# A change to a kernel

A Trainium2 kernel in raw Bass. Each change is traced through the code before it is run; then its result is given, and at the end why.

## The inputs

From the reference program:

~~~python
kernel_name = 'mk_gnn_resnorm_d2_gnn_r8_46cb7a'
~~~

The reference program's inputs, by name, type and shape:

~~~text
x: float32 [6250, 256]
src: int32 [106250]
dst: int32 [106250]
L0_gnn_hyperedge_attr: float32 [1250, 256]
L0_gnn_W: float32 [256, 256]
L0_gnn_att: float32 [1, 8, 64]
L1_gnn_W_gc: float32 [256, 256]
L1_gnn_b_gc: float32 [256]
L1_gnn_W_res: float32 [256, 256]
L1_gnn_b_res: float32 [256]
L1_gnn_Wg: float32 [256, 64]
L1_gnn_bg: float32 [64]
L1_gnn_w1: float32 [64, 256, 512]
L1_gnn_b1: float32 [64, 512]
L1_gnn_w2: float32 [64, 512, 256]
L1_gnn_b2: float32 [64, 256]
L1_gnn_gamma: float32 [256]
L1_gnn_beta: float32 [256]
~~~

## The kernel

This version passes the check below. Parts that the changes do not touch are left out, as marked.

~~~python
from contextlib import ExitStack
import concourse.bass as bass
from concourse import mybir
F32 = mybir.dt.float32
F16 = mybir.dt.float16
BF16 = mybir.dt.bfloat16
I32 = mybir.dt.int32
I16 = mybir.dt.int16
ALU = mybir.AluOpType
ACT = mybir.ActivationFunctionType
X = mybir.AxisListType.X
P = 128
NODES, FEAT = 6250, 256
NTILE = -(-NODES // P)
# ... lines 15 to 22 left out
NT = -(-2 * (EDGES // PAIR + NTILE) // 16) * 16
NTM = 4 * P
HEADS, CH = 8, 32
HYPER = 1250
# ... lines 27 to 29 left out
BANK = 512
# ... lines 31 to 41 left out
        self.eng, self.sem, self.base, self.n = eng, sem, 0, 0
# ... lines 43 to 57 left out
        self.sem, self.total = sem, 0
# ... lines 59 to 89 left out
def phase_rank(nc, k):
    with ExitStack() as ctx:
        sb = lambda n, s, d: ctx.enter_context(nc.sbuf_tensor(n, s, d))
        ps = lambda n, s, d: ctx.enter_context(nc.psum_tensor(n, s, d))
        sem = k.sem
# ... lines 95 to 141 left out
        block = ctx.enter_context(nc.Block())
# ... lines 143 to 146 left out
        def _(sp):
            sp.wait_ge(s_kset, 1)
            for j, e in enumerate((k.src, k.dst)):
                sp.dma_start(key[:, j, 0:EFULL], e[0:P * EFULL].rearrange("(p t) -> p t", t=EFULL)).then_inc(s_keys, 16)
                sp.dma_start(key[0:EREST, j, EFULL:EFULL + 1], e[P * EFULL:EDGES].rearrange("(p t) -> p t", t=1)).then_inc(s_keys, 16)
            sp.wait_ge(s_fillr, 1)
            sp.dma_start(k.SS.rearrange("(p t) c -> p t c", p=P), fill[:, :, :]).then_inc(s_fill, 16)
            sp.wait_ge(s_tabs, 1)
            for j in range(3):
                sp.dma_start(k.tab[j, :].rearrange("(p t) -> p t", p=P), tabi[:, j, :]).then_inc(s_out, 16)
            sp.wait_ge(s_out, stored)
# ... lines 158 to 185 left out
        def _(act):
            act.wait_ge(s_const, 8)
            act.activation(upper16[:, :], k.upper[:, :], ACT.Copy).then_inc(s_u16, 1)
# ... lines 189 to 276 left out
def phase_project(nc, k):
    with ExitStack() as ctx:
        sb = lambda n, s, d: ctx.enter_context(nc.sbuf_tensor(n, s, d))
        ps = lambda n, s, d: ctx.enter_context(nc.psum_tensor(n, s, d))
        sem = k.sem
# ... lines 282 to 284 left out
        xT = sb("xT", [P, 2, 2, P], F32)
# ... lines 286 to 288 left out
        pT = ps("pT", [P, 2, 2, P], F32)
        pX = ps("pX", [P, 2, BANK], F32)
        pC = ps("pC", [P, BANK], F32)
        s_w = sem("w_loaded")
# ... lines 293 to 297 left out
        s_mm = sem("projected")
# ... lines 299 to 303 left out
        idle = k.idle
        block = ctx.enter_context(nc.Block())
        @block.sync
        def _(sp):
# ... lines 308 to 316 left out
            for c in range(HCH):
                t = NTILE + c
                rows = min(P, HYPER - c * P)
# ... lines 320 to 327 left out
        def _(pool):
            scatter = k.sources.on(pool)
            scatter.columns(0, ECOLS)
            scatter.finish()
# ... lines 332 to 353 left out
        def _(pe):
            pe.wait_ge(s_w, 32)
            def transpose(u, loaded):
                pe.wait_ge(s_x[u], loaded)
                pe.sem_inc(idle["pe"], 1)
                for c in range(2):
                    last = pe.transpose(pT[:, u, c, :], xin[:, u, c * P:(c + 1) * P], k.ident[:, :])
                last.then_inc(s_tr, 1)
            def project(t, u):
# ... lines 363 to 368 left out
                last.then_inc(s_mm, 1)
# ... lines 370 to 386 left out
        def _(dve):
            o = k.order.on(dve)
            dve.memset(xin[:, :, :], 0.0).then_inc(s_xz, 1)
            dve.wait_ge(s_w, 32)
            def logits(dst, rows, n, half):
                w = attb[:, :, half * CH:(half + 1) * CH].unsqueeze(1).to_broadcast([P, n, HEADS, CH])
                pv = prod[:, 0:n * FEAT].rearrange("p (i h c) -> p i h c", h=HEADS, c=CH)
                o(dve.tensor_tensor(pv, rows.rearrange("p i (h c) -> p i h c", c=CH), w, ALU.mult))
                o(dve.tensor_reduce(dst, pv, X, ALU.add))
            for r in range(NTILE // 7):
                dve.wait_ge(s_cp, 7 * r + 9)
                logits(k.a[:, 7 * r:7 * r + 7, :], k.big1[:, 7 * r:7 * r + 7, :], 7, 0)
            for r in range(2):
                dve.wait_ge(s_cp, NTILE + 5 * r + 7)
                logits(k.bE[:, 5 * r:5 * r + 5, :], eh[:, 5 * r:5 * r + 5, :], 5, 1)
            dve.sem_inc(s_b, 1)
def phase_count(nc, k):
    with ExitStack() as ctx:
        sb = lambda n, s, d: ctx.enter_context(nc.sbuf_tensor(n, s, d))
        sem = k.sem
        Q, U = 4, 4
# ... lines 408 to 417 left out
        s_in, loaded = k.inputs(32)
# ... lines 419 to 421 left out
        s_mm = sem("counted")
# ... lines 423 to 432 left out
        idle = k.idle
        block = ctx.enter_context(nc.Block())
        @block.sync
        def _(sp):
            sp.dma_start(edges[:, :, :], k.SS.rearrange("(p t) c -> p t c", p=P)).then_inc(s_in, 16)
            sp.dma_start(tab[:, :], k.tab[0:1, :]).then_inc(s_in, 16)
            sp.wait_ge(s_z, 7)
            sp.dma_start(k.DS.rearrange("(p t) c -> p t c", p=P), fill[:, :, :]).then_inc(s_fill, 16)
            sp.wait_ge(s_in, loaded)
            with sp.Fori(0, NT // Q) as i:
                for q in range(Q // 2):
                    bucket = sp.value_load(tab[0:1, bass.ds(i * (Q // 2) + q, 1)], min_val=0, max_val=NTILE)
                    sp.wait_ge(s_evac, bucket + 1)
                    sp.sem_inc(s_go, 1)
# ... lines 447 to 470 left out
        def _(dve):
# ... lines 472 to 478 left out
            dve.wait_ge(s_in, loaded)
# ... lines 480 to 489 left out
        def _(pe):
# ... lines 491 to 493 left out
            last.then_inc(s_mm, 1)
            pe.wait_ge(s_mm, 1)
            pe.sem_inc(s_used, U)
            with pe.Fori(0, NT // (U * Q)) as i:
                for u in range(U):
                    n = i * U + u
                    for q in range(Q):
# ... lines 501 to 507 left out
                        last.then_inc(s_mm, 1)
                    pe.wait_ge(s_mm, n * Q + Q + 1)
                    pe.sem_inc(s_used, 1)
        @block.scalar
        def _(act):
            act.sem_inc(s_evac, 1)
            act.wait_ge(s_z, 7)
            act.wait_ge(s_in, loaded)
            def snapshot(b, u):
                ends = act.value_load(k.ends[0:1, bass.ds(b, 1)], min_val=1, max_val=NT)
                act.wait_ge(s_mm, ends + 1)
# ... lines 519 to 521 left out
                act.activation(snap[:, u, :], run[:, 0:HC], ACT.Copy, accum_out=k.degrun[:, bass.ds(b, 1)]).then_inc(s_snap, 1)
                act.wait_ge(s_snap, b + 1)
                act.sem_inc(s_evac, 1)
            def logs(b, u, joined):
                act.wait_ge(s_diff, b + 1)
                act.sem_inc(idle["act"], 1)
                act.activation(lc[:, u, :], lc[:, u, :], ACT.Ln, bias=tiny[:, 0:1]).then_inc(s_ln, 1)
# ... lines 529 to 532 left out
                act.activation(none[:, u, :], lc[:, u, :], ACT.Relu, bias=tiny[:, 1:2], scale=-1e28).then_inc(s_ln, 1)
                act.wait_ge(s_ln, b * 2 + 2)
                act.sem_inc(idle["act"], 1)
                act.activation(lc[:, u, :], lc[:, u, :], ACT.Copy, scale=-1.0).then_inc(s_neg, 1)
                act.wait_ge(s_neg, b + 1)
                act.sem_inc(idle["act"], 1)
                act.dma_start(k.LC[bass.ds(b, 1), :, :].rearrange("a p n -> (a p) n"), lc[:, u, :]).then_inc(s_LC[u], 16)
# ... lines 540 to 555 left out
def phase_softmax(nc, k):
    with ExitStack() as ctx:
        sb = lambda n, s, d: ctx.enter_context(nc.sbuf_tensor(n, s, d))
        ps = lambda n, s, d: ctx.enter_context(nc.psum_tensor(n, s, d))
        sem = k.sem
        HALF = HEADS // 2
# ... lines 562 to 572 left out
        rs = sb("rs", [P, 2, HEADS], F32)
        nt = sb("nt", [P, NTILE, HEADS], F32)
        dinv = sb("dinv", [P, NTILE], F32)
        xs = sb("xs", [P, HEADS, CH], F32)
# ... lines 577 to 591 left out
        idle = k.idle
        block = ctx.enter_context(nc.Block())
        row = lambda t, i: t[:, bass.ds(i, 1), :].rearrange("p a n -> p (a n)")
        @block.sync
        def _(sp):
            sp.dma_start(nb[:, :, :], k.bT[:, 0:HC].partition_broadcast(P)).then_inc(s_b, 16)
            for u in range(2):
                sp.dma_start(lc[:, u, :], k.LC[u, :, :]).then_inc(s_lc[u], 16)
            def load(i, u):
                sp.wait_ge(s_m, i * HEADS + HEADS)
                sp.sem_inc(idle["sp"], 1)
                sp.dma_start(lc[:, u, :], k.LC[bass.ds(i + 2, 1), :, :].rearrange("a p n -> (a p) n")).then_inc(s_lc[u], 16)
            with sp.Fori(0, NTILE // 2 - 1) as i:
                for u in range(2):
                    load(i * 2 + u, u)
            load(NTILE - 3, 0)
        @block.gpsimd
        def _(pool):
            scatter = k.targets.on(pool)
            for h in range(2 * NTILE):
                if h:
                    pool.wait_ge(s_pm, h + 2)
                first = min(EARLY + h * HALVES, ECOLS)
                scatter.columns(first, min(first + HALVES, ECOLS))
            scatter.finish()
        @block.vector
        def _(dve):
# ... lines 619 to 633 left out
            def inverse(i, u, g):
                hs = slice(g * HALF, (g + 1) * HALF)
                dve.wait_ge(s_den, i * 2 + g + 1)
                dve.reciprocal(rs[:, u, hs], den[:, u, hs]).then_inc(s_rs, 1)
            def scale(i, u, g):
                hs = slice(g * HALF, (g + 1) * HALF)
                dve.wait_ge(s_rs, i * 2 + g + 1)
                dve.sem_inc(idle["dve"], 1)
                dve.tensor_tensor(xs[:, hs, :], row(k.big1, i)[:, g * HALF * CH:(g + 1) * HALF * CH].rearrange("p (h c) -> p h c", c=CH),
                                  rs[:, u, hs].unsqueeze(2).to_broadcast([P, HALF, CH]), ALU.mult).then_inc(s_xs, 1)
            def half(i, u, g, before, loaded):
# ... lines 645 to 652 left out
                if g == 0:
                    dve.wait_ge(s_lc[u], loaded)
# ... lines 655 to 686 left out
        def _(act):
# ... lines 688 to 691 left out
            def split(i, u):
                act.activation(ai[:, u, :], row(a2, i), ACT.Copy).then_inc(s_ai, 1)
            def lower(i, u, h, used):
# ... lines 695 to 700 left out
                act.activation(low[:, h % HALF, :], nb[:, h, :], ACT.Identity, bias=ai[:, u, HEADS + h:HEADS + h + 1],
                               scale=0.2).then_inc(s_low, 1)
# ... lines 703 to 707 left out
            def keep(i, u):
# ... lines 709 to 711 left out
                act.activation(row(k.rD, i), rs[:, u, :], ACT.Copy).then_inc(s_kept, 1)
            def half(i, u, g, before, more):
# ... lines 714 to 733 left out
                act.activation(den[:, u, h:h + HALF], asum[:, u, h:h + HALF], ACT.Identity, bias=eps[:, :]).then_inc(s_den, 1)
# ... lines 735 to 766 left out
def phase_messages_back(nc, k):
    with ExitStack() as ctx:
        sb = lambda n, s, d: ctx.enter_context(nc.sbuf_tensor(n, s, d))
        ps = lambda n, s, d: ctx.enter_context(nc.psum_tensor(n, s, d))
        sem = k.sem
        Q, B = 4, 4
        NI = NT // Q
        ROW = FEAT + HEADS
# ... lines 775 to 785 left out
        rows = sb("rowsS", [P, B, Q, ROW], F32)
# ... lines 787 to 792 left out
        s_in, loaded = k.inputs(48)
# ... lines 794 to 810 left out
        s_mm = sem("messages_summed")
        s_add = sem("messages_kept")
        idle = k.idle
        block = ctx.enter_context(nc.Block())
        @block.sync
        def _(sp):
            sp.dma_start(Rl[:, :], k.total[:, 0:HYPER]).then_inc(s_in, 16)
            sp.dma_start(edges[:, :, :], k.SS.rearrange("(p t) c -> p t c", p=P)).then_inc(s_in, 16)
            sp.dma_start(tab[:, :], k.tab[2:3, :]).then_inc(s_in, 16)
            sp.wait_ge(s_oe, HCH // 2 + 1)
            sp.dma_start(k.OEB.rearrange("(c p) n -> p c n", p=P), oeb[:, :, :]).then_inc(s_tb, 16)
        @block.gpsimd
        def _(pool):
            bound = pool.to_reg(HCH * P - 1)
            pool.wait_ge(s_tb, 16)
            pool.wait_ge(s_idx, 1)
            for n in range(NI):
                if n >= B:
                    pool.wait_ge(s_mm, (n - B) * (Q // 2) + Q // 2)
                for q in range(Q):
                    pool.indirect_dma_start(rows[:, n % B, q, :], None, k.OEB[:, :],
                                            bass.IndirectOffsetOnAxis(ap=idx[:, n * Q + q:n * Q + q + 1], axis=0),
                                            bounds_check=bound).then_inc(s_g[n % B], 16)
        @block.tensor
        def _(pe):
            pe.wait_ge(s_in, loaded)
# ... lines 837 to 849 left out
            def transpose(n, u):
                pe.wait_ge(s_oh, n + 1)
                pe.wait_ge(s_Tc, n + 1)
                pe.sem_inc(idle["pe"], 1)
                for q in range(Q):
                    last = pe.transpose(pO[:, u % 2, q, :], oh[:, u % B, q, :], k.ident[:, :])
                last.then_inc(s_T, 1)
# ... lines 857 to 866 left out
            def sums(n, u):
                pe.wait_ge(s_mul, n + 1)
                pe.sem_inc(idle["pe"], 1)
                for q in range(Q):
                    g = q // 2
                    if q % 2 == 0:
                        pe.wait_ge(s_add, n * (Q // 2) + g + 1)
                        pe.sem_inc(idle["pe"], 1)
                    last = pe.matmul(pm[:, (u % 2) * (Q // 2) + g, 0:FEAT], oh[:, u % B, q, :], rows[:, u % B, q, 0:FEAT],
                                     start=(q % 2 == 0), stop=(q % 2 == 1))
                    if q % 2:
                        last.then_inc(s_mm, 1)
# ... lines 879 to 887 left out
            with pe.Fori(0, NI // B - 1) as i:
                for u in range(B):
                    step(i * B + u, u, B)
            for u in range(B):
                step(NI - B + u, u, B - u)
        @block.scalar
        def _(act):
            act.wait_ge(s_in, loaded)
            for r in range(HCH // 2):
                act.wait_ge(s_tp, r + 1)
                act.activation(oeb[:, 2 * r:2 * r + 2, 0:FEAT], pO[:, r % 2, :, :].rearrange("p (c g) n -> p c (g n)", c=2),
                               ACT.Copy).then_inc(s_oe, 1)
            act.activation(oeb[:, :, FEAT:], k.bE[:, :, :], ACT.Copy).then_inc(s_oe, 1)
            act.sem_inc(s_Tc, 2)
            def buckets(n, u):
                at = [act.value_load(tab[0:1, bass.ds(n * (Q // 2) + q, 1)], min_val=0, max_val=NTILE - 1) for q in range(Q // 2)]
                act.wait_ge(s_U, n + 1)
                act.sem_inc(idle["act"], 1)
                for q in range(Q // 2):
                    act.activation(uq[:, u % 2, q, :, :].rearrange("p s n -> p (s n)"),
                                   u3[:, bass.ds(at[q], 1), :, :].rearrange("p a s n -> p (a s n)"), ACT.Copy).then_inc(s_uq, 1)
            def copy(n, u):
# ... lines 910 to 912 left out
                act.activation(ohT[:, u % 2, :, :], pO[:, u % 2, :, :], ACT.Copy).then_inc(s_Tc, 1)
# ... lines 914 to 929 left out
            with act.Fori(0, NI // B - 1) as i:
                for u in range(B):
                    step(i * B + u, u, B)
            for u in range(B):
                step(NI - B + u, u, B - u)
        @block.vector
        def _(dve):
# ... lines 937 to 946 left out
            dve.memset(k.big1[:, :, :], 0.0).then_inc(s_z, 1)
            dve.wait_ge(s_in, loaded)
            dve.tensor_scalar(idx[:, :], edges[:, :, 1], 0.0, None, ALU.max).then_inc(s_idx, 1)
            dve.wait_ge(s_bc, 1)
            for c, n in banks(0, HYPER):
                o(dve.tensor_scalar(binv[:, c:c + n], pm[:, c // BANK, 0:n], 1.0, None, ALU.max))
# ... lines 953 to 959 left out
            def prepare(n, u):
                dve.tensor_tensor(oh[:, u % B, :, :], k.iota[:, :].unsqueeze(1).to_broadcast([P, Q, P]),
                                  edges[:, bass.ds(n * Q, Q), 0:1].to_broadcast([P, Q, P]), ALU.is_equal).then_inc(s_oh, 1)
            def exponents(n, u, gathered):
                uu = pU[:, u % 2, 0:Q * 2 * HEADS].rearrange("p (q h) -> p q h", q=Q)
                b = rows[:, u % B, :, FEAT:]
# ... lines 966 to 972 left out
            def weigh(n, u):
                r = rows[:, u % B, :, 0:FEAT].rearrange("p q (h c) -> p q h c", c=CH)
                dve.wait_ge(s_e, n + 1)
                dve.tensor_tensor(r, r, w[:, u % 2, :, :].unsqueeze(3).to_broadcast([P, Q, HEADS, CH]), ALU.mult).then_inc(s_mul, 1)
            def buckets(n):
                return [dve.value_load(tab[0:1, bass.ds(n * (Q // 2) + g, 1)], min_val=0, max_val=NTILE - 1) for g in range(Q // 2)]
            def add(n, u, at):
                for g in range(Q // 2):
                    m = k.big1[:, bass.ds(at[g], 1), :].rearrange("p a n -> p (a n)")
# ... lines 982 to 989 left out
            def step(n, u, gathered, more):
                at = buckets(n - 1)
                dve.wait_ge(s_mm, n * (Q // 2))
# ... lines 993 to 999 left out
            def last(n, u, gathered):
                at = buckets(n - 1)
                dve.wait_ge(s_mm, n * (Q // 2))
                dve.sem_inc(idle["dve"], 1)
                if n + 1 < NI:
                    exponents(n + 1, u + 1, gathered)
                add(n - 1, u - 1, at)
                if n + 1 < NI:
                    weigh(n + 1, u + 1)
            with dve.Fori(0, NI // B - 1) as i:
# ... lines 1010 to 1012 left out
                o.leave(NI // B - 1)
            for u in range(1, B + 1):
                last(NI - B + u, u, 16 * Q * (NI // B))
            dve.wait_ge(s_add, NI * (Q // 2) + Q)
def phase_first_norm(nc, k):
    with ExitStack() as ctx:
        sb = lambda n, s, d: ctx.enter_context(nc.sbuf_tensor(n, s, d))
        ps = lambda n, s, d: ctx.enter_context(nc.psum_tensor(n, s, d))
# ... lines 1021 to 1027 stand in the diff
        rstd = sb("rstd", [P, NTILE], F32)
# ... lines 1029 to 1034 stand in the diff
        s_e = sem("target_edges_loaded")
        s_x = [sem("xc_loaded0"), sem("xc_loaded1")]
        s_used = sem("xc_used")
        s_dg = sem("degree_ready")
        s_dq = sem("degree_root_ready")
        s_v = sem("variance_ready")
        s_sd = sem("deviation_ready")
        s_n = sem("rows_normalised")
        s_tr = sem("rows_turned")
# ... lines 1044 to 1049 stand in the diff
        rows = lambda t, r, n: t[r * K * P:(r * K + n) * P, :].rearrange("(i p) n -> p i n", p=P)
        @block.sync
        def _(sp):
            def load(r):
                u = r % 2
                if r >= 2:
                    sp.wait_ge(s_used, r - 1)
                full = K if r < NR - 1 else K - 1
                sp.dma_start(xc[:, u, 0:full, :], rows(k.x, r, full)).then_inc(s_x[u], 16)
                if full < K:
                    sp.dma_start(xc[0:LAST, u, full, :], k.x[(NTILE - 1) * P:NODES, :]).then_inc(s_x[u], 16)
# ... lines 1061 to 1068 stand in the diff
            for r in range(NR):
                if r + 2 < NR:
                    load(r + 2)
# ... lines 1072 to 1077 stand in the diff
            pool.tensor_copy(k.idxT[:, :], k.edgesT[:, :, 1]).then_inc(s_gi, 1)
# ... lines 1079 to 1085 stand in the diff
                if t >= 2:
                    pe.wait_ge(s_xT, t - 1)
                for c in range(2):
                    last = pe.transpose(pT[:, u, c * P:(c + 1) * P], k.big1[:, t, c * P:(c + 1) * P], k.ident[:, :])
                last.then_inc(s_tr, 1)
            def multiply(t):
                u = t % 2
# ... lines 1093 to 1100 stand in the diff
                if t + 1 < NTILE:
                    turn(t + 1)
                multiply(t)
        @block.scalar
        def _(act):
            def root(r):
                act.wait_ge(s_v, r + 1)
                act.activation(rstd[:, r * K:(r + 1) * K], rstd[:, r * K:(r + 1) * K], ACT.Sqrt).then_inc(s_sd, 1)
            def copy(t):
                act.wait_ge(s_tr, t + 1)
                if t >= 2:
                    act.wait_ge(s_mm, t - 1)
                act.activation(xT[:, t % 2, :, :].rearrange("p c n -> p (c n)"), pT[:, t % 2, 0:FEAT], ACT.Copy).then_inc(s_xT, 1)
            def scale(t):
                r, c = t // K, t % K
                act.wait_ge(s_mm, t + 1)
                if r >= 2 and c == 0:
                    act.wait_ge(s_st[r % 2], 16 * (r // 2))
                act.activation(hs[:, r % 2, c, :], pX[:, t % 2, 0:FEAT], ACT.Copy, scale=dsq[:, t:t + 1]).then_inc(s_h, 1)
            act.wait_ge(s_dg, 1)
            act.activation(dsq[:, :], dsq[:, :], ACT.Sqrt).then_inc(s_dq, 1)
            root(0)
            act.wait_ge(s_dq, 2)
            for t in range(NTILE):
                if t % K == 0 and t // K + 1 < NR:
                    root(t // K + 1)
                copy(t)
                if t:
                    scale(t - 1)
            scale(NTILE - 1)
        @block.vector
        def _(dve):
            o = k.order.on(dve)
            o(dve.tensor_scalar(dsq[:, :], k.deg[:, :], 1.0, None, ALU.max))
            dve.sem_inc(s_dg, 1)
            def statistics(r):
                sl = slice(r * K, (r + 1) * K)
                y = k.big1[:, sl, :]
                yh = y.rearrange("p i (h c) -> p i h c", c=CH)
                o(dve.tensor_tensor(yh, yh, k.rD[:, sl, :].unsqueeze(3).to_broadcast([P, K, HEADS, CH]), ALU.mult))
                dve.wait_ge(s_x[r % 2], 16 * (r // 2 + 1) + (16 if r == NR - 1 else 0))
                o(dve.tensor_tensor(y, y, xc[:, r % 2, :, :], ALU.add))
                dve.sem_inc(s_used, 1)
                for t in range(r * K, (r + 1) * K):
                    last = dve.bn_stats(st[:, t, :], k.big1[:, t, :])
# ... lines 1146 to 1148 left out
                o(last)
                o(dve.tensor_scalar(rstd[:, sl], mv[:, sl, 1], EPS_LN, None, ALU.add))
                dve.sem_inc(s_v, 1)
            def normalise(r):
                sl = slice(r * K, (r + 1) * K)
                dve.wait_ge(s_sd, r + 1)
                o(dve.reciprocal(rstd[:, sl], rstd[:, sl]))
# ... lines 1156 to 1169 stand in the diff
        ps = lambda n, s, d: ctx.enter_context(nc.psum_tensor(n, s, d))
        sem = k.sem
        Q, B = 4, 4
# ... lines 1173 to 1200 stand in the diff
        block = ctx.enter_context(nc.Block())
# ... lines 1202 to 1220 stand in the diff
        @block.gpsimd
        def _(pool):
            bound = pool.to_reg(NTILE * P - 1)
            for n in range(NI):
                if n >= B:
                    pool.wait_ge(s_mm, (n - B) * (Q // 2) + Q // 2)
                for q in range(Q):
                    pool.indirect_dma_start(rows[:, n % B, q, 0:FEAT], None, k.H[:, :],
                                            bass.IndirectOffsetOnAxis(ap=idx[:, n * Q + q:n * Q + q + 1], axis=0),
# ... lines 1230 to 1239 stand in the diff
                pe.wait_ge(s_g[u], i * (16 * Q) + 16 * Q)
                pe.sem_inc(idle["pe"], 1)
                for q in range(Q):
                    g = q // 2
                    if q % 2 == 0:
                        pe.wait_ge(s_add, n * (Q // 2) + g + 1)
                        pe.sem_inc(idle["pe"], 1)
                    last = pe.matmul(pm[:, (u % 2) * (Q // 2) + g, 0:FEAT + 1], oh[:, u, q, :], rows[:, u, q, :],
# ... lines 1248 to 1290 stand in the diff
            dve.memset(rows[:, :, :, FEAT:], 1.0).then_inc(s_m0, 1)
            dve.memset(zero[:, :], 0.0).then_inc(s_z, 1)
            def prepare(n, u):
                dve.tensor_tensor(oh[:, u, :, :], k.iota[:, :].unsqueeze(1).to_broadcast([P, Q, P]),
                                  edges[:, bass.ds(n * Q, Q), 0:1].to_broadcast([P, Q, P]), ALU.is_equal).then_inc(s_oh, 1)
            def add(n, u, more):
                to = [dve.value_load(tab[0:1, bass.ds(n * (Q // 2) + g, 1)], min_val=0, max_val=NTILE - 1) for g in range(Q // 2)]
                dve.wait_ge(s_mm, n * (Q // 2) + Q // 2)
# ... lines 1299 to 1301 left out
                for g in range(Q // 2):
                    m = k.big2[:, bass.ds(to[g], 1), :].rearrange("p a n -> p (a n)")
# ... lines 1304 to 1307 left out
            with dve.Fori(0, NI // B - 1) as i:
                for u in range(B):
                    add(i * B + u, u, True)
            for u in range(B):
                add(NI - B + u, u, False)
def phase_route(nc, k):
    with ExitStack() as ctx:
        sb = lambda n, s, d: ctx.enter_context(nc.sbuf_tensor(n, s, d))
        ps = lambda n, s, d: ctx.enter_context(nc.psum_tensor(n, s, d))
        sem = k.sem
        G, E = 7, EXPERTS
        NR = NTILE // G
# ... lines 1320 to 1348 left out
        p3 = ps("p3", [P, 2, BANK], F32)
        pL = ps("pL", [P, 2, BANK], F32)
        pR = ps("pR", [P, 2, BANK], F32)
        pS = ps("pS", [P, BANK], F32)
        s_w, loaded = k.inputs(32)
# ... lines 1354 to 1372 left out
        block = ctx.enter_context(nc.Block())
        @block.sync
        def _(sp):
            def load(r):
# ... lines 1377 to 1379 left out
                sp.dma_start(rr[:, u, :, :], k.R[r * G * P:(r + 1) * G * P, :].rearrange("(i p) n -> p i n", p=P)).then_inc(s_rr[u], 16)
            load(0)
            sp.dma_start(Wg[:, :, :], k.Wg.rearrange("(c p) n -> p c n", p=P)).then_inc(s_w, 16)
            sp.dma_start(bg[:, :], k.bg.partition_broadcast(P)).then_inc(s_w, 16)
# ... lines 1384 to 1386 left out
            for r in range(2, NR):
# ... lines 1388 to 1392 left out
        def _(pool):
            bound = pool.to_reg(SLOTS - 1)
            pool.iota(tn2[:, :], [[1, 2]], base=0, channel_multiplier=2,
                      allow_small_or_imprecise_dtypes=True).then_inc(s_cst, 1)
            pool.affine_select(out=rowmask[:, :], in_=k.ones[:, 0:1], compare_op=ALU.is_ge, fill=0.0,
                               base=LAST - 1, pattern=[[0, 1]], channel_multiplier=-1).then_inc(s_cst, 1)
            pool.iota(ebase[:, :], [[CAP, E]], base=0, channel_multiplier=0,
                      allow_small_or_imprecise_dtypes=True).then_inc(s_cst, 1)
            for r in range(NR):
                pool.wait_ge(s_idx, r + 1)
                for t in range(r * G, (r + 1) * G):
                    for j in range(2):
                        pool.indirect_dma_start(k.xbuf[:, :], bass.IndirectOffsetOnAxis(ap=sidx[:, t, j:j + 1], axis=0),
                                                k.big2[:, t, 0:FEAT], None, bounds_check=bound,
                                                oob_is_err=False).then_inc(s_sc, 16)
            pool.wait_ge(s_sc, 32 * NTILE)
        @block.tensor
        def _(pe):
            pe.wait_ge(s_w, loaded)
            def turn(t):
# ... lines 1413 to 1416 left out
                for c in range(2):
                    last = pe.transpose(p3[:, u, c * P:(c + 1) * P], k.big2[:, t, c * P:(c + 1) * P], k.ident[:, :])
# ... lines 1419 to 1427 left out
            def ranks(r):
# ... lines 1429 to 1434 left out
                pe.matmul(pR[:, u, 0:G * E], k.ones[:, :], flat(cum[:, u, 0:G, :]), start=False, stop=True).then_inc(s_pr, 1)
# ... lines 1436 to 1446 left out
            pe.matmul(pS[:, 0:E], k.ones[:, :], cum[:, (NR - 1) % 2, G, :], start=True, stop=True).then_inc(s_tot, 1)
        @block.scalar
        def _(act):
            act.wait_ge(s_sq, 1)
            act.activation(din[:, :], din[:, :], ACT.Sqrt).then_inc(s_sq, 1)
            for t in range(NTILE):
                act.wait_ge(s_tr3, t + 1)
                if t >= 2:
                    act.wait_ge(s_lg, t - 1)
                act.activation(x3T[:, t % 2, :, :].rearrange("p c n -> p (c n)"), p3[:, t % 2, 0:2 * P], ACT.Copy).then_inc(s_x3T, 1)
            act.wait_ge(s_dv, 1)
            act.activation(k.gate[:, 1, :], v[:, 1, :], ACT.Exp).then_inc(s_ex, 1)
        @block.vector
        def _(dve):
# ... lines 1461 to 1473 left out
            dve.wait_ge(s_w, loaded)
# ... lines 1475 to 1555 left out
def phase_experts(nc, k):
    with ExitStack() as ctx:
        sb = lambda n, s, d: ctx.enter_context(nc.sbuf_tensor(n, s, d))
        ps = lambda n, s, d: ctx.enter_context(nc.psum_tensor(n, s, d))
        sem = k.sem
        HK = HID // P
        B = 4
# ... lines 1563 to 1572 left out
        xT = sb("xTe", [P, 2, 2, P], F32)
        hT = sb("hT", [P, 2, HK, P], F32)
        y = sb("ye", [P, 2, FEAT], F32)
        pT = ps("pTe", [P, 2, BANK], F32)
        pH = ps("pH", [P, 2, HK, P], F32)
        pY = ps("pY", [P, 2, BANK], F32)
        s_in, loaded = k.inputs(48)
# ... lines 1580 to 1588 left out
        s_h = sem("hidden_summed")
# ... lines 1590 to 1594 left out
        idle = k.idle
        block = ctx.enter_context(nc.Block())
# ... lines 1597 to 1602 left out
        def _(sp):
# ... lines 1604 to 1606 left out
            sp.wait_ge(s_in, loaded)
# ... lines 1608 to 1610 left out
            def load(t, u, i):
# ... lines 1612 to 1614 left out
                sp.sem_inc(idle["sp"], 1)
                sp.dma_start(xt[:, u, :], k.xbuf[bass.ds(at * P, P), :]).then_inc(s_lx[u], 16)
                sp.dma_start(w1[:, u, :, :], k.w1[bass.ds(e, 1), :, :].rearrange("a (c p) n -> p (a c) n", p=P)).then_inc(s_ld[u], 16)
                sp.dma_start(w2[:, u, :, :], k.w2[bass.ds(e, 1), :, :].rearrange("a (c p) n -> p (a c) n", p=P)).then_inc(s_ld[u], 16)
                sp.dma_start(b2[:, u, :], k.b2parts[bass.ds(e, 1), :, :].rearrange("a j n -> (a j) n")).then_inc(s_ld[u], 16)
            tiles(sp, load)
        @block.tensor
        def _(pe):
            pe.wait_ge(s_in, loaded)
# ... lines 1624 to 1628 left out
            pe.sem_inc(s_h, 2)
            pe.wait_ge(s_b, 1)
            def turn(t, w, loaded):
                u = w % 2
                pe.wait_ge(s_lx[w], loaded)
# ... lines 1634 to 1638 left out
            def hidden(t, w, loaded):
                u = w % 2
                pe.wait_ge(s_ld[w], loaded)
# ... lines 1642 to 1648 left out
                last.then_inc(s_h, 1)
# ... lines 1650 to 1674 left out
        def _(act):
            act.wait_ge(s_in, loaded)
            act.sem_inc(s_g, 2)
            act.wait_ge(s_b, 1)
            def body(t, u, i):
                e = act.value_load(tab[0:1, bass.ds(t, 1)], min_val=0, max_val=EXPERTS - 1)
                act.wait_ge(s_h, t + 3)
                act.wait_ge(s_y, t + B - 1)
                act.sem_inc(idle["act"], 1)
                for c in range(HK):
                    last = act.activation(hT[:, u % 2, c, :], pH[:, u % 2, c, :], ACT.Gelu, bias=b1T[:, c, bass.ds(e, 1)])
                last.then_inc(s_g, 1)
            tiles(act, body)
        @block.vector
        def _(dve):
            o = k.order.on(dve)
            dve.memset(ones3[:, :], 1.0).then_inc(s_o3, 1)
            dve.wait_ge(s_in, loaded)
# ... lines 1693 to 1698 left out
            dve.tensor_copy(b1T[:, :, :].rearrange("p c e -> p (c e)"), pT[:, 0, 0:HK * EXPERTS]).then_inc(s_b, 1)
            dve.sem_inc(s_xT, 2)
            dve.sem_inc(s_yc, 2)
            def rows(t, u):
                dve.wait_ge(s_tr, t + 1)
                dve.wait_ge(s_h, t + 1)
                dve.tensor_copy(xT[:, u % 2, :, :].rearrange("p c n -> p (c n)"), pT[:, u % 2, 0:FEAT]).then_inc(s_xT, 1)
# ... lines 1706 to 1720 left out
        def _(pool):
            pool.sem_inc(s_yfree, 2)
            def store(t, u, stored):
                pool.wait_ge(s_yc, t + 3)
                pool.sem_inc(idle["pool"], 1)
                pool.dma_start(k.ybuf[bass.ds(t * P, P), :], y[:, u, :]).then_inc(s_st[u], 16)
                pool.wait_ge(s_st[u], stored)
                pool.sem_inc(s_yfree, 1)
            with pool.Fori(0, MT // 2) as i:
                for u in range(2):
                    store(i * 2 + u, u, i * 16 + 16)
            store(MT - 1, 0, 16 * (MT // 2) + 16)
def phase_last_norm(nc, k):
    with ExitStack() as ctx:
        sb = lambda n, s, d: ctx.enter_context(nc.sbuf_tensor(n, s, d))
        ps = lambda n, s, d: ctx.enter_context(nc.psum_tensor(n, s, d))
        sem = k.sem
        K, B, S = 7, 6, 4
        NR = NTILE // K
        rows = sb("crows", [P, B, 2, FEAT], F32)
# ... lines 1741 to 1745 left out
        scale = sb("scaleL", [P, FEAT], F32)
# ... lines 1747 to 1752 left out
        s_in, loaded = k.inputs(32)
# ... lines 1754 to 1762 left out
        s_r = sem("column_deviation_ready")
# ... lines 1764 to 1770 left out
        block = ctx.enter_context(nc.Block())
        @block.sync
        def _(sp):
            sp.dma_start(gb[:, 0, :], k.gamma.partition_broadcast(P)).then_inc(s_in, 16)
            sp.dma_start(gb[:, 1, :], k.beta.partition_broadcast(P)).then_inc(s_in, 16)
            for r in range(NR):
                sp.wait_ge(s_o, (r + 1) * K)
                full = K if r < NR - 1 else K - 1
                sp.dma_start(k.out[r * K * P:(r * K + full) * P, :].rearrange("(i p) n -> p i n", p=P),
                             k.big1[:, r * K:r * K + full, :]).then_inc(s_out, 16)
            sp.dma_start(k.out[(NTILE - 1) * P:NODES, :], k.big1[0:LAST, NTILE - 1, :]).then_inc(s_out, 16)
            sp.wait_ge(s_out, stored)
        @block.gpsimd
        def _(pool):
            bound = pool.to_reg(MT * P - 1)
            for t in range(NTILE):
                if t >= B:
                    pool.wait_ge(s_add, 2 * (t - B + 1))
                for j in range(2):
                    pool.indirect_dma_start(rows[:, t % B, j, :], None, k.ybuf[:, :],
                                            bass.IndirectOffsetOnAxis(ap=k.gidx[:, t, j:j + 1], axis=0),
                                            bounds_check=bound).then_inc(s_g[t % B], 16)
                if t == 0:
                    pool.affine_select(out=mask[:, :], in_=k.ones[:, :], compare_op=ALU.is_ge, fill=0.0,
                                       base=LAST - 1, pattern=[[0, P]], channel_multiplier=-1).then_inc(s_mask, 1)
            pool.wait_ge(s_off, 1)
            for r in range(NR):
                x = k.big1[:, r * K:(r + 1) * K, :]
                pool.tensor_tensor(x, x, offset[:, :].unsqueeze(1).to_broadcast([P, K, FEAT]), ALU.add).then_inc(s_xo, 1)
        @block.tensor
        def _(pe):
            for t in range(K):
                pe.wait_ge(s_y, t + 1)
                last = pe.matmul(pc[:, 0, 0:FEAT], k.ones[:, :], k.big2[:, t, 0:FEAT], start=(t == 0), stop=(t == K - 1))
            last.then_inc(s_p, 1)
            for t in range(NTILE):
                last_tile = t == NTILE - 1
                if last_tile:
                    pe.wait_ge(s_mask, 1)
                w = mask if last_tile else k.ones
                pe.wait_ge(s_f, t + 1)
                pe.matmul(pc[:, 1, 0:FEAT], w[:, :], k.big2[:, t, 0:FEAT], start=(t == 0), stop=last_tile)
                pe.wait_ge(s_sq, t + 1)
                pe.matmul(pc[:, 2, 0:FEAT], w[:, :], sq[:, t % S, :], start=(t == 0), stop=last_tile).then_inc(s_sum, 1)
        @block.scalar
        def _(act):
# ... lines 1817 to 1822 left out
            act.activation(scale[:, :], scale[:, :], ACT.Sqrt).then_inc(s_r, 1)
# ... lines 1824 to 1827 left out
            for r in range(NR):
# ... lines 1829 to 1831 left out
                for t in range(r * K, (r + 1) * K):
                    act.activation(k.big1[:, t, :], k.big1[:, t, :], ACT.Identity, bias=nmr[:, t:t + 1],
                                   scale=rstd[:, t:t + 1]).then_inc(s_o, 1)
        @block.vector
        def _(dve):
            o = k.order.on(dve)
            dve.wait_ge(s_in, loaded)
            def add(t, sums):
# ... lines 1840 to 1845 left out
                dve.sem_inc(sums, 1)
# ... lines 1847 to 1863 left out
            dve.wait_ge(s_r, 1)
# ... lines 1865 to 1896 left out
def gnn_resnorm_kernel(nc, x, src, dst, attr, W, att, W_gc, b_gc, W_res, b_res, Wg, bg, w1, b1, w2, b2, gamma, beta, out):
    with ExitStack() as ctx:
        k = Ctx()
        k.x, k.src, k.dst, k.attr, k.W, k.att, k.out = x, src, dst, attr, W, att, out
        k.W_gc, k.b_gc, k.W_res, k.b_res, k.Wg, k.bg = W_gc, b_gc, W_res, b_res, Wg, bg
        k.w1, k.b1, k.w2, k.b2, k.gamma, k.beta = w1, b1, w2, b2, gamma, beta
        k.sem = lambda n: ctx.enter_context(nc.semaphore(n))
# ... lines 1904 to 1907 left out
        k.idle = {e: k.sem("idle_" + e) for e in ("pool", "act", "pe", "sp", "dve")}
        k.inputs = Shared(k.sem("inputs_loaded"))
# ... lines 1910 to 1912 left out
        sb = lambda n, s, d: ctx.enter_context(nc.sbuf_tensor(n, s, d))
# ... lines 1914 to 1924 left out
        k.R = k.dram("residual_rows", (NTILE * P, FEAT), F32)
        k.bT = k.dram("b_rows", (HEADS, HCH * P), F32)
        k.ident = sb("ident", [P, P], F32)
        k.upper = sb("upper", [P, P], F32)
        k.ones = sb("ones", [P, P], F32)
# ... lines 1930 to 1936 left out
        k.big1 = sb("big1", [P, NTILE, FEAT], F32)
        lasting, k.sem = k.sem, early_sem
# ... lines 1939 to 1960 left out
        k.sem = lasting
# ... lines 1962 to 1991 left out
~~~

## The check

Each version is built for the chip and then run in the instruction-level simulator with its race detector on. The run must end, and the outputs must be finite and agree with the reference within bounds. A version can fail by a data race, a semaphore race, a deadlock, NaN or inf, wrong values, a read of memory that it has not written, or a refusal by the build. The simulator fills memory that was never written with NaN and refuses most reads of bytes that still belong to an earlier tile.

## Change 1, to the kernel above

~~~diff
--- before.py
+++ after.py
@@ -1021,7 +1021,8 @@
         sem = k.sem
         K = 7
         NR = NTILE // K
-        Wc = sb("W_gc_in", [P, 2, FEAT], F32)
+        Wc = sb("W_both", [P, 2, 2 * FEAT], F32)
+        bias = sb("bias_both", [P, 2, FEAT], F32)
         xc = sb("xc", [P, 2, K, FEAT], F32)
         st = sb("row_stats", [P, NTILE, 6], F32)
         mv = sb("mean_var", [P, NTILE, 2], F32)
@@ -1029,6 +1030,7 @@
         dsq = sb("dsq", [P, NTILE], F32)
         xT = sb("xT1", [P, 2, 2, P], F32)
         hs = sb("h_rows", [P, 2, K, FEAT], F32)
+        rs = sb("res_rows", [P, 2, K, FEAT], F32)
         pT = ps("pT1", [P, 2, BANK], F32)
         pX = ps("pX1", [P, 2, BANK], F32)
         s_w = sem("W_gc_loaded")
@@ -1044,6 +1046,8 @@
         s_xT = sem("turned_rows_copied")
         s_mm = sem("h_summed")
         s_h = sem("h_ready")
+        s_r = sem("res_ready")
+        s_rst = [sem("res_stored0"), sem("res_stored1")]
         s_st = [sem("h_stored0"), sem("h_stored1")]
         s_gi = sem("gather_prepared")
         block = ctx.enter_context(nc.Block())
@@ -1061,8 +1065,13 @@
             def store(r):
                 sp.wait_ge(s_h, (r + 1) * K)
                 sp.dma_start(rows(k.H, r, K), hs[:, r % 2, :, :]).then_inc(s_st[r % 2], 16)
+                sp.wait_ge(s_r, (r + 1) * K)
+                sp.dma_start(rows(k.R, r, K), rs[:, r % 2, :, :]).then_inc(s_rst[r % 2], 16)
             load(0)
-            sp.dma_start(Wc[:, :, :], k.W_gc.rearrange("(c p) n -> p c n", p=P)).then_inc(s_w, 16)
+            sp.dma_start(Wc[:, :, 0:FEAT], k.W_gc.rearrange("(c p) n -> p c n", p=P)).then_inc(s_w, 16)
+            sp.dma_start(Wc[:, :, FEAT:], k.W_res.rearrange("(c p) n -> p c n", p=P)).then_inc(s_w, 16)
+            sp.dma_start(bias[:, 0, :], k.b_gc.partition_broadcast(P)).then_inc(s_w, 16)
+            sp.dma_start(bias[:, 1, :], k.b_res.partition_broadcast(P)).then_inc(s_w, 16)
             load(1)
             sp.dma_start(k.edgesT[:, :, :], k.DS.rearrange("(p t) c -> p t c", p=P)).then_inc(s_e, 16)
             sp.dma_start(k.tabT[:, :], k.tab[1:2, :]).then_inc(s_e, 16)
@@ -1072,6 +1081,8 @@
                 store(r)
             sp.wait_ge(s_st[0], 16 * ((NR + 1) // 2))
             sp.wait_ge(s_st[1], 16 * (NR // 2))
+            sp.wait_ge(s_rst[0], 16 * ((NR + 1) // 2))
+            sp.wait_ge(s_rst[1], 16 * (NR // 2))
         @block.gpsimd
         def _(pool):
             pool.wait_ge(s_e, 32)
@@ -1079,7 +1090,7 @@
             pool.memset(k.big2[:, :, :], 0.0).then_inc(s_gi, 1)
         @block.tensor
         def _(pe):
-            pe.wait_ge(s_w, 16)
+            pe.wait_ge(s_w, 64)
             def turn(t):
                 u = t % 2
                 pe.wait_ge(s_n, t + 1)
@@ -1093,8 +1104,9 @@
                 pe.wait_ge(s_xT, t + 1)
                 if t >= 2:
                     pe.wait_ge(s_h, t - 1)
+                    pe.wait_ge(s_r, t - 1)
                 for c in range(2):
-                    last = pe.matmul(pX[:, u, 0:FEAT], xT[:, u, c, :], Wc[:, c, :], start=(c == 0), stop=(c == 1))
+                    last = pe.matmul(pX[:, u, :], xT[:, u, c, :], Wc[:, c, :], start=(c == 0), stop=(c == 1))
                 last.then_inc(s_mm, 1)
             turn(0)
             for t in range(NTILE):
@@ -1156,14 +1168,23 @@
                 for t in range(r * K, (r + 1) * K):
                     y = k.big1[:, t, :]
                     dve.tensor_scalar(y, y, mv[:, t, 0:1], rstd[:, t:t + 1], ALU.subtract, ALU.mult).then_inc(s_n, 1)
+            def residual(r):
+                if r >= 2:
+                    dve.wait_ge(s_rst[r % 2], 16 * (r // 2))
+                for t in range(r * K, (r + 1) * K):
+                    dve.wait_ge(s_mm, t + 1)
+                    dve.tensor_tensor(rs[:, r % 2, t - r * K, :], pX[:, t % 2, FEAT:], bias[:, 0, :], ALU.add).then_inc(s_r, 1)
             statistics(0)
             dve.wait_ge(s_dq, 1)
             o(dve.reciprocal(dsq[:, :], dsq[:, :]))
             dve.sem_inc(s_dq, 1)
+            dve.wait_ge(s_w, 64)
+            o(dve.tensor_tensor(bias[:, 0, :], bias[:, 0, :], bias[:, 1, :], ALU.add))
             for r in range(NR):
                 if r + 1 < NR:
                     statistics(r + 1)
                 normalise(r)
+                residual(r)
 def phase_gather(nc, k):
     with ExitStack() as ctx:
         sb = lambda n, s, d: ctx.enter_context(nc.sbuf_tensor(n, s, d))
@@ -1173,28 +1194,13 @@
         edges, tab, idx = k.edgesT, k.tabT, k.idxT
         oh = sb("ohT", [P, B, Q, P], F32)
         rows = sb("rows", [P, B, Q, FEAT + 1], F32)
-        Wr = sb("W_res_in", [P, 2, FEAT], F32)
-        bias = sb("bias_rows", [2, FEAT], F32)
-        xs = sb("x_row", [P, FEAT], F32)
-        xT = sb("xTr", [P, 2, P], F32)
-        res = sb("res_rows", [P, FEAT], F32)
         zero = sb("zeroE", [P, ZCOLS], F32)
         pm = ps("pm", [P, 2 * (Q // 2), BANK], F32)
-        pT = ps("pTr", [P, BANK], F32)
-        pX = ps("pXr", [P, BANK], F32)
-        s_w, loaded = k.inputs(48)
         s_m0 = sem("ones_column_set")
         s_oh = sem("oh_ready")
         s_g = [sem("rows_gathered%d" % b) for b in range(B)]
         s_mm = sem("rows_summed")
         s_add = sem("m_added")
-        s_rxs = sem("res_staged")
-        s_rtr = sem("res_turned")
-        s_rxT = sem("res_turned_copied")
-        s_rmm = sem("res_summed")
-        s_rev = sem("res_copied")
-        s_rst = sem("res_landed")
-        s_rfree = sem("res_buffer_free")
         s_z = sem("zeroE_ready")
         s_zf, stored = k.stores(16 * (SLOTS * FEAT // (P * ZCOLS)))
         idle = k.idle
@@ -1202,19 +1208,12 @@
         NI = NT // Q
         @block.sync
         def _(sp):
-            sp.dma_start(Wr[:, :, :], k.W_res.rearrange("(c p) n -> p c n", p=P)).then_inc(s_w, 16)
-            sp.dma_start(bias[0:1, :], k.b_gc.rearrange("(a n) -> a n", a=1)).then_inc(s_w, 16)
-            sp.dma_start(bias[1:2, :], k.b_res.rearrange("(a n) -> a n", a=1)).then_inc(s_w, 16)
-            sp.sem_inc(s_rfree, 1)
             sp.wait_ge(s_z, 1)
             flat = k.xbuf[0:SLOTS, :].rearrange("(p r) n -> p (r n)", p=P)
             with sp.Fori(0, NTILE) as i:
-                sp.wait_ge(s_rev, i + 2)
+                sp.wait_ge(s_mm, i * (B * Q // 2) + 2)
                 sp.sem_inc(idle["sp"], 1)
-                sp.dma_start(k.R[bass.ds(i * P, P), :], res[:, :]).then_inc(s_rst, 16)
                 sp.dma_start(flat[:, bass.ds(i * ZCOLS, ZCOLS)], zero[:, :]).then_inc(s_zf, 16)
-                sp.wait_ge(s_rst, i * 16 + 16)
-                sp.sem_inc(s_rfree, 1)
             for c in range(NTILE, SLOTS * FEAT // (P * ZCOLS)):
                 sp.dma_start(flat[:, c * ZCOLS:(c + 1) * ZCOLS], zero[:, :]).then_inc(s_zf, 16)
             sp.wait_ge(s_zf, stored)
@@ -1230,10 +1229,7 @@
                                             bounds_check=bound).then_inc(s_g[n % B], 16)
         @block.tensor
         def _(pe):
-            pe.wait_ge(s_w, loaded)
             pe.wait_ge(s_m0, 1)
-            pe.sem_inc(s_rmm, 1)
-            pe.sem_inc(s_rtr, 1)
             def sums(i, u):
                 n = i * B + u
                 pe.wait_ge(s_oh, n + 1)
@@ -1248,43 +1244,9 @@
                                      start=(q % 2 == 0), stop=(q % 2 == 1))
                     if q % 2:
                         last.then_inc(s_mm, 1)
-            with pe.Fori(0, NTILE) as i:
-                sums(i, 0)
-                pe.wait_ge(s_rxs, i + 1)
-                pe.wait_ge(s_rxT, i + 1)
-                pe.sem_inc(idle["pe"], 1)
-                for c in range(2):
-                    last = pe.transpose(pT[:, c * P:(c + 1) * P], xs[:, c * P:(c + 1) * P], k.ident[:, :])
-                last.then_inc(s_rtr, 1)
-                sums(i, 1)
-                pe.wait_ge(s_rxT, i + 2)
-                pe.wait_ge(s_rev, i + 1)
-                pe.sem_inc(idle["pe"], 1)
-                pe.matmul(pX[:, 0:FEAT], k.ones[0:2, :], bias[:, :], start=True, stop=False)
-                for c in range(2):
-                    last = pe.matmul(pX[:, 0:FEAT], xT[:, c, :], Wr[:, c, :], start=False, stop=(c == 1))
-                last.then_inc(s_rmm, 1)
-                sums(i, 2)
-                sums(i, 3)
-            with pe.Fori(NTILE, NI // B) as i:
+            with pe.Fori(0, NI // B) as i:
                 for u in range(B):
                     sums(i, u)
-        @block.scalar
-        def _(act):
-            act.sem_inc(s_rxT, 1)
-            act.sem_inc(s_rev, 1)
-            with act.Fori(0, NTILE) as i:
-                act.wait_ge(s_rtr, i + 1)
-                act.sem_inc(idle["act"], 1)
-                act.activation(xs[:, :], k.big1[:, bass.ds(i, 1), :].rearrange("p a n -> p (a n)"), ACT.Copy).then_inc(s_rxs, 1)
-                act.wait_ge(s_rtr, i + 2)
-                act.wait_ge(s_rmm, i + 1)
-                act.sem_inc(idle["act"], 1)
-                act.activation(xT[:, :, :].rearrange("p c n -> p (c n)"), pT[:, 0:FEAT], ACT.Copy).then_inc(s_rxT, 1)
-                act.wait_ge(s_rmm, i + 2)
-                act.wait_ge(s_rfree, i + 1)
-                act.sem_inc(idle["act"], 1)
-                act.activation(res[:, :], pX[:, 0:FEAT], ACT.Copy).then_inc(s_rev, 1)
         @block.vector
         def _(dve):
             dve.sem_inc(s_add, Q)
~~~

### Trace

1. Hunks in the diff's order.
- `Wc` grows to `[P, 2, 512]` F32, and `bias` `[P, 2, 256]` is new.
- `rs` `[P, 2, 7, 256]` is new; `pX` stays at two banks.
- Semaphores `s_r` and `s_rst[0..1]` are new.
- sp: `store(r)` also waits on `s_r` and writes `k.R`. There are four loads on `s_w`, and two closing waits on `s_rst`.
- pe: waits `s_w` 64; `multiply` also waits `s_r`, and the matmul writes all 512 columns of bank `u`.
- dve: `residual(r)` is new, the two bias rows are summed, and `residual(r)` is called after `normalise(r)`.
- `phase_gather`: the whole residual path goes (`Wr`, `bias`, `xs`, `xT`, `res`, `pT`, `pX`, seven semaphores, the ACT block). sp's zero fill is paced on `s_mm`, and pe has one loop.

2. Sizes. NODES = 6250 gives NTILE = 49; with K = 7, NR = 7. The growth in SBUF per partition is 2048 B for `Wc`, 2048 B for `bias` and 14336 B for `rs`, 18432 B in all. NT depends on lines left out, so the total cannot be formed here.

3. Operand legality. The matmul output `pX[:, u, :]` is 512 fp32, 2048 B, exactly one bank; the PSUM page of the Trainium skill allows up to 512 output columns within one bank. The moving operand `Wc[:, c, :]` has 512 columns. `residual` reads one operand from PSUM and one from SBUF and writes SBUF, so it has at most one PSUM tensor input. All are legal.

4. Are the new bytes written before they are read? Four DMAs of 16 on `s_w` total 64. They fill `Wc` columns 0:256 and 256:512 and both rows of `bias`. PE and DVE both wait for 64, the full sum, so no partial set of completions can meet the wait. The in-place bias sum goes through `o(...)`, the ordering helper whose body is left out; the passing code uses it for dependent DVE operations, but its exact mechanism is not visible. Row 0 is then read by `residual`. Nothing printed shows a fault.

5. Buffer reuse of `rs`. For r = 2, `residual` waits `s_rst[0]` >= 16, which `store(0)` supplies. For r = 6 it waits 48, after stores 0, 2 and 4. Slot 1 at r = 5 waits 32, after stores 1 and 3. The closing waits are 16 * 4 = 64 on slot 0 (rounds 0, 2, 4, 6) and 48 on slot 1 (1, 3, 5). The counts match.

6. PSUM reuse of `pX`. `multiply(2)` writes bank 0 again. It waits `s_h` >= 1 and `s_r` >= 1, so both readers of tile 0 are done. For t = 48 both waits are 47, which covers tile 46. Write after read is closed by these lines.

7. Two readers of one bank. ACT's `scale(t)` waits `s_mm` >= t + 1 and reads `pX[:, t % 2, 0:FEAT]`. DVE's `residual` waits on the same value and reads `pX[:, t % 2, FEAT:]`. Does anything order them? No wait leads from `s_h` to DVE or from `s_r` to ACT before the read. The PSUM page says that two engines reading one bank and quadrant at once collide, disjoint columns included. This is a real hazard on the chip. Whether it appears in the check depends on overlap in time and on how the detector treats two reads, so it stays a candidate.

8. Can the new wait on DVE complete? DVE's queue order is:
- `statistics(0)`
- r = 0: `statistics(1)`, `normalise(0)`, `residual(0)`
- r = 1: `statistics(2)`, `normalise(1)`, `residual(1)`

`normalise(0)` raises `s_n` to 7, for tiles 0 to 6. `normalise(1)` would raise it from 7 to 14, but it comes after all of `residual(0)`.

9. PE's order is `turn(0)`, then for each t `turn(t + 1)` before `multiply(t)`. `turn(t)` holds `pe.wait_ge(s_n, t + 1)`. By hand:
- t = 0: `turn(1)` needs `s_n` >= 2, which is met; `multiply(0)` gives `s_mm` = 1.
- t = 1: `turn(2)` needs 3, met; `s_mm` = 2.
- t = 5: `turn(6)` needs 7, met by `normalise(0)`; `multiply(5)` gives `s_mm` = 6.
- t = 6: `turn(7)` needs `s_n` >= 8. Only `normalise(1)` can supply the eighth increment. `multiply(6)`, which would make `s_mm` = 7, stands behind this wait.

10. DVE inside `residual(0)` goes through t = 0 to 5 on `s_mm` 1 to 6. At t = 6 it executes `dve.wait_ge(s_mm, t + 1)`, that is 7. PE waits for `s_n` = 8 from DVE, and DVE waits for `s_mm` = 7 from PE. Could another engine break the cycle? `s_n` is incremented only by `normalise`, and `s_mm` only by `multiply`, in the printed code. ACT's `copy(6)` can finish on `s_tr` = 7, but it raises `s_xT`, which neither stuck wait reads. The sequencers issue in program order, and PE's partial reorder window pulls only weight loads ahead, not matmuls past a wait on the sequencer. The cycle closes on every schedule.

11. Was this order sound before the change? DVE then went from `normalise(0)` to `statistics(2)` and `normalise(1)` with no wait on `s_mm`, so `turn(7)` was always fed. The new call alone adds the return edge. The other new waits before this point are met: `multiply(2)` to `multiply(5)` need `s_r` from 1 to 4, and `residual(0)` delivers them.

12. sp at that moment: `load(2)` waits `s_used` >= 1, met. `store(0)` waits `s_h` >= 7, which needs `scale(6)` and so `s_mm` = 7; it hangs as a consequence. The phase never ends.

13. `phase_gather`. `s_mm` rises by 2 per n, 8 per trip of i. sp waits `i * 8 + 2`: 2, then 10, and at i = 48, 386. The removed pe loops covered trips 0 to NI // B, and the single loop covers the same range. With `xs`, `res` and their PSUM banks gone, no printed line still waits on `s_rxs`, `s_rtr`, `s_rxT`, `s_rmm`, `s_rev`, `s_rst` or `s_rfree`. This part closes, though the run never reaches it.

14. Weighing. The wait cycle of steps 9 and 10 is certain: PE before `turn(7)`, DVE at tile 6 of `residual(0)`. The shared-bank reads of step 7 start earlier, at tile 0, but depend on timing and on read pairs being reported. The forecast is a hang in `phase_first_norm`, with a reported bank conflict as the lesser alternative.

Verdict before the run: it deadlocks (chance of passing: 2 in 100).

### Result

The version failed with a data race.

~~~text
PsumBankConflict: PSUM bank conflict (core 0): Activation READ(pX1) and the earlier DVE READ(pX1) both use PSUM bank 2, partitions 0-31, and nothing orders them: the earlier instruction is DVE instruction #5444 and engine Activation is only synchronized with DVE instructions through #5438.
Prior Instruction I-9005 : DVE TensorTensor wait:S[h_summed]>=1 out=[dt.float32@res_rows_set:[[3584, 128], [1, 256]]] in=[dt.float32@pX1_set+256:[[1024, 128], [1, 256]], dt.float32@bias_both_set:[[512, 128], [1, 256]]] op=AluOpType.add  update:S[res_ready]++1
Current Instruction I-8679 : ACT Activation wait:S[h_summed]>=1 out=[dt.float32@h_rows_set:[[3584, 128], [1, 256]]] in=[dt.float32@pX1_set:[[1024, 128], [1, 256]], 0, dt.float32@dsq_set:[[49, 128], [1, 1]], 0] func=ActivationFunctionType.Copy  update:S[h_ready]++1
~~~

## Trying a fix

Step 7 found this fault: at tile 0 DVE #5444 and the ACT copy both wait only `h_summed` >= 1 and read bank 2 of `pX1`; ACT knows DVE through #5438. The repair below orders the readers and also breaks the cycle of steps 8 to 10.

~~~diff
--- before.py
+++ after.py
@@ -1173,5 +1173,5 @@
                     dve.wait_ge(s_rst[r % 2], 16 * (r // 2))
                 for t in range(r * K, (r + 1) * K):
-                    dve.wait_ge(s_mm, t + 1)
+                    dve.wait_ge(s_h, t + 1)
                     dve.tensor_tensor(rs[:, r % 2, t - r * K, :], pX[:, t % 2, FEAT:], bias[:, 0, :], ALU.add).then_inc(s_r, 1)
             statistics(0)
@@ -1185,5 +1185,7 @@
                     statistics(r + 1)
                 normalise(r)
-                residual(r)
+                if r:
+                    residual(r - 1)
+            residual(NR - 1)
 def phase_gather(nc, k):
     with ExitStack() as ctx:
~~~

Waiting on `s_h` puts DVE's read after ACT's `scale(t)`, hence after the matmul; `multiply(t + 2)` still waits for both. `residual(r - 1)` now follows `normalise(r)`, so `turn(7)` gets `s_n` = 8 and `root(2)` its `s_v` = 3 before DVE waits for tile 6. `load(3)` behind `store(0)` needs only `residual(0)`, which precedes `statistics(3)`. No memory is added. The remaining risk is the rewritten gather phase, which the first run never reached. Chance of passing: 88 in 100.

The patched version passed the check.

The run confirms that the patched version ends with good values and no bank conflict; it was not run on a chip. Both hunks passed together, neither tested alone. Waiting on `s_h` cures the conflict, giving up the two reads' overlap within a bank; the rest of the change stays, `residual` one round later.

## Why change 1 failed

The deciding rule is stated by the message and by the Trainium skill's PSUM page: two engines on one bank and quadrant need an order, even for two reads of disjoint columns. Before the change only ACT read `pX`, and `s_mm` and `s_h` ordered it against PE. On a chip, the same page measured overlapping ScalarE and VectorE reads raising `PSUM_COLLISION`, mostly with wrong data.

The trace in hindsight. Step 7 found the exact pair but left it "a candidate" that "depends on overlap in time and on how the detector treats two reads". The message settles both doubts: the detector reports two reads, as the PSUM page's rule includes reads against reads, and it names a missing order ("nothing orders them"), not an overlap in time.

Step 14 then ranked the hang first because it is certain. The missing order is equally certain, and it is met at tile 0, while the cycle of steps 9 and 10 closes only at tile 6.

The cycle itself recounts correctly, but no run showed it, as the conflict stopped the failing run first. The patched version lacks it, because `normalise(r + 1)` now comes before `residual(r)`.

To carry over. When a change brings a second engine to a PSUM bank, look for a chain of waits that orders every two accesses by different engines to the same bank and quadrant, reads against reads and disjoint columns included. Two accesses that are only released by the same semaphore have no such order. Rank it by the first tile that meets it, before any hang that closes at a later tile.
